# A change to a kernel

A Trainium2 kernel in Tile for eight cores. Each change is traced through the code before it is run; then its result is given, and at the end why.

## The inputs

From the reference program:

~~~python
kernel_name = 'mk_adj_preln_d1_adj_r2_a017d9'
_drawn_inputs = setup_float32
def setup_float32(seed: int=0):
    np.random.seed(seed)
    _w = jnp.asarray
    def _rec_inputs():
        import jax
        import jax.numpy as jnp
        _gk = jax.random.key(0)
        x = -0.0002928 + 1 * jax.random.normal(jax.random.fold_in(_gk, 1), (8192, 256), jnp.float32)
        _w = (1.0 + jnp.arange(8192, dtype=jnp.float32)) ** (-0.5)
        _w = _w / _w.mean()
        _pij = jnp.clip(0.000244141 * _w[:, None] * _w[None, :], 0.0, 1.0)
        _a = jax.random.uniform(jax.random.fold_in(_gk, 2), (8192, 8192)) < _pij
        _a = jnp.logical_or(_a, jnp.eye(8192, dtype=bool))
        _af = _a.astype(jnp.float32)
        _af = _af * jax.random.uniform(jax.random.fold_in(_gk, 3), (8192, 8192), jnp.float32, 0.05, 1)
        adj = _af
        return (x, adj)
    x, adj = _rec_inputs()
    def _L0_gnn_setup():
        import jax, jax.numpy as jnp
        import numpy as np
        EPS = 1e-08
        key = jax.random.key(0)
        k1, k2, k3, k4 = jax.random.split(key, 4)
        N, IN, OUT = (4096, 256, 256)
        x = jax.random.normal(k1, (N, IN), dtype=jnp.float32)
        adj = jax.random.uniform(k2, (N, N), dtype=jnp.float32)
        W = jax.random.normal(k3, (OUT, IN), dtype=jnp.float32) * (1.0 / np.sqrt(IN))
        b = jax.random.normal(k4, (OUT,), dtype=jnp.float32) * 0.01
        return {'x': x, 'adj': adj, 'W': W, 'b': b}
    _L0_gnn_all = _L0_gnn_setup()
    _L0_gnn_in = {k: v for k, v in _L0_gnn_all.items() if k in ('W', 'b')}
    del _L0_gnn_all
    return {'x': x, 'adj': adj, 'L0_gnn_W': _L0_gnn_in['W'], 'L0_gnn_b': _L0_gnn_in['b']}
def setup_float32(seed=0):
    import zlib
    import numpy as np
    out = dict(_drawn_inputs(seed))
    spreads = {}
    factors = {'L0_gnn_b': 7.393}
    for name, (base, spread) in spreads.items():
        noise = np.random.default_rng([zlib.crc32(name.encode()), seed]).standard_normal(out[name].shape)
        drawn = base * np.exp(spread * noise) if base else spread * noise
        out[name] = jnp.asarray(drawn.astype(out[name].dtype))
    for name, factor in factors.items():
        out[name] = (out[name] * factor).astype(out[name].dtype)
    return out
def setup_inputs():
    return {k: jnp.asarray(v).astype(jnp.bfloat16) for k, v in setup_float32(0).items()}
~~~

## The kernel

This version passes the check below.

~~~python
from concourse import mybir
import concourse.bass as bass
from concourse.masks import make_identity
from concourse.libnrt import ArmIdentity, PhysicalAddress
from concourse.replica_groups import get_dma_mask_from_physical
BF = mybir.dt.bfloat16
F32 = mybir.dt.float32
AF = mybir.ActivationFunctionType
ALU = mybir.AluOpType
ENG = mybir.EngineType
D = 256
NK = 8
NU = 16
GROUP = [list(range(8))]
ARMS = 128
PROMPT = (5, 6, 7, 8, 9)
NPE = 5
STEPS = [(u, None) for u in range(5)] + [(5, 0), (5, 1), (6, None), (7, 0), (7, 1), (8, 0), (9, 0), (8, 1), (9, 1),
                                         (10, None), (11, 0), (11, 1), (12, None), (13, 0), (13, 1), (14, None),
                                         (15, 0), (15, 1)]
FINAL = {u: s for s, (u, A) in enumerate(STEPS)}
PLACE = [(0, 0), (1, 0), (2, 0), (0, 0), (1, 0), (2, 0), (2, 1), (0, 0), (1, 0), (1, 1), (2, 0), (0, 0), (2, 1), (0, 1),
         (1, 0), (2, 0), (2, 1), (0, 0), (1, 0), (1, 1), (2, 0), (0, 0), (0, 1)]
DEFER = {4: 0, 6: 0}
SLOT = [0, 1, 2, 3, 4, 5, 6, 7, 8, 9, 10, 10, 11, 11, 11, 11]
PREP = {0: 0.9, 1: 0.6, 2: 0.3, 3: 0.6, 4: 0.3, 5: 0.6}
def input_shard_spec():
    rows = (("core_a", "core_b", "hbm"), None)
    return {"adj": rows, "x": rows}
def plan():
    load = [5.6, 9.2, 13.4, 17.3, 21.2, 23.5, 25.0, 28.9, 31.0, 32.7, 35.0, 36.9, 39.2, 41.5, 45.3, 47.5, 49.3, 53.0,
            54.9, 57.0, 60.8, 63.1, 64.7]
    t_z = [load[FINAL[u]] + (5.6 if u < NPE else 5.0 if u in PROMPT else 8.0) for u in range(NU)]
    t_z = [max(t_z[v] for v in range(NU) if SLOT[v] == SLOT[u]) for u in range(NU)]
    t_tr = {}
    for s, (u, A) in enumerate(STEPS):
        for half in range(2) if A is None else [A]:
            t_tr[u // 2, half] = load[s] + (2.8 if u < 2 else 1.7 if A == 0 else 2.3 if u < NPE else 3.5 if A is None else 3.5)
    events = [(load[FINAL[u]] + 0.95, 1.2, ("sum", u)) for u in range(NPE)]
    events += [(load[FINAL[u]] + 2.2, c, ("prep", u)) for u, c in PREP.items()]
    events.sort()
    todo = {m: list(range(NU)) for m in range(NK)}
    begun = set()
    items = [[] for _ in STEPS]
    t, s, c = 5.5, 0, 0.526
    while any(todo.values()):
        while s + 1 < len(STEPS) and load[s + 1] - 1.0 <= t and not any(e[2][1] <= STEPS[s][0] and FINAL[e[2][1]] <= s for e in events):
            s += 1
        if events and events[0][0] <= t + 0.5 * c:
            t0, cost, item = events.pop(0)
            items[s].append(item)
            t = max(t, t0) + cost
            continue
        best = None
        for m in range(NK):
            if not todo[m] or (m % 2 and m - 1 not in begun):
                continue
            u = todo[m][0]
            if t_tr[m, u // 8] > t or t_z[u] > t:
                continue
            left = len(todo[m]) if t < t_z[NU - 1] else 1000 - (m // 2 + 4 * (m % 2))
            if best is None or left > best[0]:
                best = (left, m, u)
        if best is None:
            if 0 < s <= FINAL[11]:
                items[s].append(None)
            t += 0.16
            continue
        _, m, u = best
        todo[m].pop(0)
        begun.add(m)
        items[s].append((m, u))
        t += c
    return items
def kernel(tc, ins, outs):
    nc = tc.nc
    adj, x, W, bvec = ins["adj"], ins["x"], ins["L0_gnn_W"], ins["L0_gnn_b"]
    out = outs[0]
    items = plan()
    pid = nc.sync.partition_id()
    phys = {ArmIdentity(k, n=ARMS).logical: k for k in range(ARMS)}
    with tc.sbuf_pool(name="res", bufs=1) as res, \
         tc.sbuf_pool(name="junkp", bufs=1) as junkp, \
         tc.sbuf_pool(name="work", bufs=2) as work, \
         tc.psum_pool(name="accp", bufs=1) as accp, \
         tc.psum_pool(name="psp", bufs=1) as psp, \
         tc.manual_schedule(engines={ENG.PE, ENG.DVE, ENG.Activation, ENG.SP, ENG.Pool}):
        prep_pool = tc.sbuf_pool(name="prep", bufs=1)
        prep = prep_pool.__enter__()
        adjT = [res.tile([128, 32, 128], F32, name=f"adjT{k}") for k in range(NK)]
        adjB = [t[:].bitcast(BF).rearrange("p b (i t) -> p b i t", t=2) for t in adjT]
        zr = [res.tile([128, 2, 2, D], BF, name=f"zr{u}") for u in range(NU)]
        natb = [res.tile([128, 2, 2048], BF, name=f"nat{i}") for i in range(3)]
        acc = [accp.tile([128, 2, D], F32, name=f"acc{m}") for m in range(4)]
        xh = [res.tile([128, 2, D], BF, name=f"x{h}") for h in range(4)]
        xs = [xh[k // 2][:, k % 2] for k in range(NK)]
        z0s = [res.tile([128, D], BF, name=f"z0_{k}") for k in range(NK)]
        dis = res.tile([128, NK], F32, name="dis")
        adj_q = adj[:, :].rearrange("i (a c) -> a i c", a=4)
        def load_step(s):
            (u, A), (j, half) = STEPS[s], PLACE[s]
            for I in range(2):
                rows = slice(64 * u + 32 * I, 64 * u + 32 * I + 32)
                if A is None:
                    for a in range(4):
                        nc.sync.dma_start(out=natb[j][32 * a:32 * a + 32, I], in_=adj[rows, 2048 * a:2048 * a + 2048])
                else:
                    for h in range(2):
                        c0, c1 = 1024 * h + 512 * A, 1024 * half + 512 * h
                        nc.sync.dma_start(out=natb[j][:, I, c1:c1 + 512], in_=adj_q[:, rows, c0:c0 + 512])
        x_v = x[:, :].rearrange("(h k p) d -> h p k d", p=128, k=2)
        w_nat = prep.tile([128, 2, D], BF, name="w_nat")
        b_bc = res.tile([128, D], BF, name="b_bc")
        nc.sync.dma_start(out=xh[0][:], in_=x_v[0])
        nc.scalar.dma_start(out=w_nat[:], in_=W[:, :].rearrange("(o p) d -> p o d", p=128))
        nc.scalar.dma_start(out=xh[1][:], in_=x_v[1])
        load_step(0)
        nc.sync.dma_start(out=xh[2][:], in_=x_v[2])
        load_step(1)
        nc.sync.dma_start(out=xh[3][:], in_=x_v[3])
        load_step(2)
        eps5 = res.tile([128, 1], F32, name="eps5")
        nc.vector.memset(eps5[:], 1e-5)
        eps8 = res.tile([128, 1], F32, name="eps8")
        nc.vector.memset(eps8[:], 1e-8)
        warm = res.tile([128, 1], F32, name="warm")
        nc.scalar.activation(warm[:], eps5[:], AF.Sqrt)
        ident = prep.tile([128, 128], BF, name="ident")
        make_identity(nc, ident[:])
        m32 = res.tile([128, 32], BF, name="m32")
        with nc.allow_low_precision(reason="zeros and ones"):
            nc.vector.tensor_reduce(m32[:], ident[:].rearrange("p (b i) -> p i b", b=4),
                                    axis=mybir.AxisListType.X, op=ALU.add)
        wT = prep.tile([128, 2, D], BF, name="wT")
        wps = psp.tile([128, 2, D], BF, name="tp")
        for ii in range(2):
            for o in range(2):
                nc.tensor.transpose(wps[:, ii, 128 * o:128 * o + 128], w_nat[:, o, 128 * ii:128 * ii + 128], ident[:])
        nc.scalar.copy(wT[:], wps[:])
        rstd = [res.tile([128, 2], F32, name=f"rstd{p}") for p in range(4)]
        mv = res.tile([128, 2, 2], F32, name="mv")
        st = res.tile([128, 2, 6], F32, name="st")
        nm = [res.tile([128, 2], F32, name=f"nm{p}") for p in range(4)]
        sv = [res.tile([128, 2], F32, name=f"sv{p}") for p in range(4)]
        ys, tps, yTs, zps = {}, {}, {}, {}
        def junk_act(n, rows=slice(0, 128)):
            return junkp.tile([128, 2048], mybir.dt.uint8, name="ja")[rows, 0:n]
        def prep_n(p, j):
            nc.scalar.activation(junk_act(D), xh[p][:, j], AF.Copy, scale=-1.0 / D, accum_out=nm[p][:, j:j + 1])
        def prep_v(p, j):
            nc.scalar.activation(junk_act(D), xh[p][:, j], AF.Square, bias=nm[p][:, j:j + 1],
                                 accum_out=sv[p][:, j:j + 1])
        def prep_q(p):
            nc.scalar.activation(rstd[p][:], sv[p][:], AF.Sqrt, bias=eps5[:], scale=1.0 / D)
        def prep_r(p):
            nc.vector.reciprocal(rstd[p][:], rstd[p][:])
        def prep_y(p, j):
            k = 2 * p + j
            ys[k] = prep.tile([128, D], BF, name="y", bufs=4)
            if p:
                nc.scalar.activation(ys[k][:], xs[k], AF.Relu, bias=nm[p][:, j:j + 1])
            else:
                nc.vector.tensor_scalar(ys[k][:], xs[k], mv[:, j, 0:1], 0.0, op0=ALU.subtract, op1=ALU.max)
        def prep_t(p):
            tp = tps[p] = psp.tile([128, 2, 2, 128], BF, name="tp")
            for j in range(2):
                for ii in range(2):
                    nc.tensor.transpose(tp[:, j, ii], ys[2 * p + j][:, 128 * ii:128 * ii + 128], ident[:])
        def prep_c(p):
            yTs[p] = prep.tile([128, 2, 2, 128], BF, name="yT")
            nc.scalar.copy(yTs[p][:], tps[p][:])
        def prep_m(p):
            zps[p] = psp.tile([128, 2, D], F32, name=f"zp{p % 2}")
            for j in range(2):
                for ii in range(2):
                    nc.tensor.matmul(zps[p][:, j], lhsT=yTs[p][:, j, ii], rhs=wT[:, ii], start=ii == 0, stop=ii == 1)
        def prep_z(k):
            nc.scalar.activation(z0s[k][:], zps[k // 2][:, k % 2], AF.Copy, scale=rstd[k // 2][:, k % 2:k % 2 + 1])
        for j in range(2):
            nc.vector.bn_stats(st[:, j], xs[j])
        for j in range(2):
            nc.vector.bn_aggr(mv[:, j], st[:, j])
        for j in range(2):
            prep_y(0, j)
        nc.scalar.activation(rstd[0][:], mv[:, :, 1], AF.Sqrt, bias=eps5[:], scale=1.0)
        prep_r(0)
        prep_t(0)
        prep_c(0)
        for j in range(2):
            prep_n(1, j)
            prep_v(1, j)
        for j in range(2):
            prep_y(1, j)
        dve_fill = {1: [(prep_r, 1)], 3: [(prep_r, 2)], 4: [(prep_r, 3)]}
        pe_fill = {0: [(prep_m, 0), (prep_t, 1)], 1: [(prep_m, 1)], 2: [(prep_t, 2)], 3: [(prep_m, 2)], 4: [(prep_t, 3)],
                   5: [(prep_m, 3)]}
        stats = {p: [(f, p, j) for f in (prep_n, prep_v) for j in range(2)] for p in range(2, 4)}
        relus = {p: [(prep_y, p, j) for j in range(2)] for p in range(2, 4)}
        act_fill = {0: [(prep_z, 1), (prep_q, 1), (prep_c, 1)], 1: stats[2] + relus[2] + [(prep_q, 2)],
                    2: [(prep_z, 2), (prep_z, 3), (prep_c, 2)] + stats[3],
                    3: relus[3] + [(prep_q, 3), (prep_z, 4), (prep_z, 5)], 4: [(prep_c, 3)], 9: [(prep_z, 6)],
                    11: [(prep_z, 7)]}
        parts = [res.tile([128, 2, 2], F32, name=f"parts{i}") for i in range(6)]
        for ps in parts:
            nc.gpsimd.memset(ps[:], 0.0)
        def run(table, u):
            for f, *args in table.get(u, []):
                f(*args)
        idle = acc[3][:, 0]
        started = [False] * NK
        def unit_product(m, u):
            bank = acc[m // 2]
            for b in range(2):
                for t in range(2):
                    st_ = (m % 2 == 0) and not started[m]
                    started[m] = True
                    nc.tensor.matmul(bank[:, m % 2], lhsT=adjB[m][:, 2 * u + b, :, t], rhs=zr[u][:, b, t],
                                     start=st_, stop=u == NU - 1 and b == 1 and t == 1, skip_group_check=True)
        gats = {}
        split = {u for u, A in STEPS if A is not None}
        def parts_of(u):
            return parts[u % 4] if u in split else parts[4 + u % 2]
        sqs = {}
        rs = psp.tile([128, D], F32, name="rs")
        deg5 = res.tile([128, 1], F32, name="deg5")
        def sum_rows(u):
            for c in range(0, 2048, D):
                for I in range(2):
                    r0 = 64 * (u % 2) + 32 * I
                    nc.tensor.matmul(rs[r0:r0 + 32], lhsT=m32[:], rhs=natb[PLACE[FINAL[u]][0]][:, I, c:c + D],
                                     start=c == 0, stop=c == 2048 - D, skip_group_check=True)
        def gather(u):
            ps = parts_of(u)
            gat = gats[u] = work.tile([32, 4, 4], F32, name="gat")
            eng = nc.vector if u in PROMPT else nc.gpsimd
            for q in range(4):
                eng.tensor_copy(gat[:, q], ps[32 * q:32 * q + 32].rearrange("p i j -> p (i j)"))
        def root(u):
            if u < NPE:
                rows = slice(64 * (u % 2), 64 * (u % 2) + 64)
                nc.scalar.activation(junk_act(D, rows), rs[rows], AF.Copy, accum_out=deg5[rows])
                sq = sqs[u] = work.tile([128, 1], F32, name="sq")
                nc.scalar.activation(sq[rows], deg5[rows], AF.Sqrt, bias=eps8[rows], scale=1.0)
            else:
                deg = work.tile([32, 2], F32, name="deg")
                nc.vector.tensor_reduce(deg[:], gats[u][:].rearrange("p q (i j) -> p i q j", i=2),
                                        axis=mybir.AxisListType.XY, op=ALU.add)
                sq = sqs[u] = work.tile([32, 2], F32, name="sq2")
                nc.scalar.activation(sq[:], deg[:], AF.Sqrt, bias=eps8[0:32], scale=1.0)
        def invert(u):
            k, b0 = u // 2, 64 * (u % 2)
            if u < NPE:
                nc.vector.reciprocal(dis[b0:b0 + 64, k:k + 1], sqs[u][b0:b0 + 64])
            else:
                for I in range(2):
                    nc.vector.reciprocal(dis[b0 + 32 * I:b0 + 32 * I + 32, k:k + 1], sqs[u][:, I:I + 1])
        with tc.collective(replica_groups=GROUP, shared_outs=[z[:] for z in zr], sems=SLOT[-1] + 2) as cc:
            sems = cc.sems
            def send(u):
                k, b0 = u // 2, 64 * (u % 2)
                z = z0s[k]
                nc.vector.tensor_scalar(z[b0:b0 + 64], z0s[k][b0:b0 + 64], dis[b0:b0 + 64, k:k + 1], None,
                                        op0=ALU.mult)
                for t in range(2):
                    n = cc.remote_dma_broadcast_einops(
                        zr[u][:, :, t], z[b0 + t:b0 + 64:2], remote_sem=sems[SLOT[u]], local_sem=sems[-1],
                        repeat="R (b q) f -> S (R q) b f", sizes=dict(q=16))
                if u == NU - 1 or SLOT[u] != SLOT[u + 1]:
                    mine = [v for v in range(NU) if SLOT[v] == SLOT[u]]
                    cc.wait_inc(sems[SLOT[u]], 2 * len(mine) * n, acquire=[zr[v][:] for v in mine])
            def freed_by(s):
                whole = STEPS[s][1] is None
                return max((FINAL[STEPS[r][0]] if STEPS[r][0] < NPE else r for r in range(s) if PLACE[r][0] == PLACE[s][0] and
                            (whole or STEPS[r][1] is None or PLACE[r] == PLACE[s])), default=-1)
            pending, loaded = None, 3
            for _ in range(10):
                nc.tensor.matmul(idle, lhsT=ident[:], rhs=xs[0], start=True, stop=True, skip_group_check=True)
            for s, (u, A) in enumerate(STEPS):
                k, h = u // 2, u % 2
                j, half = PLACE[s]
                nat, ps = natb[j], parts_of(u)
                def act_sum(I, i, c0, c1):
                    nc.scalar.activation(junk_act(c1 - c0), nat[:, I, c0:c1], AF.Copy, accum_out=ps[:, I, i:i + 1])
                def dve_sum(I, i, c0, c1):
                    jd = junkp.tile([128, 1024], BF, name="jd")
                    nc.vector.tensor_scalar(jd[:, 0:c1 - c0], nat[:, I, c0:c1], 1.0, None, op0=ALU.mult, op1=ALU.add,
                                            accum_out=ps[:, I, i:i + 1])
                def transpose(I):
                    n, c0, b0 = (32, 0, 0) if A is None else (16, 1024 * half, 16 * A)
                    src = nat[:, I, c0:c0 + 64 * n].bitcast(F32).rearrange("p (h b q) -> p b h q", h=2, q=16)
                    nc.vector.transpose(adjT[k][:, b0:b0 + n, 64 * h + 32 * I:64 * h + 32 * I + 32], src)
                final = s == FINAL[u]
                prompt = final and u in PROMPT
                c0 = 1024 * half
                if u < NPE:
                    for I in range(2):
                        transpose(I)
                        if not I:
                            run(dve_fill, u)
                elif A is None:
                    act_sum(0, 0, 0, 2048)
                    transpose(0)
                    if pending is not None:
                        root(pending)
                    act_sum(1, 0, 0, 1024)
                    dve_sum(1, 1, 1024, 2048)
                    if pending is not None:
                        invert(pending)
                        send(pending)
                    transpose(1)
                else:
                    act_sum(0, A, c0, c0 + 1024)
                    transpose(0)
                    if pending in DEFER:
                        invert(pending)
                        send(pending)
                    (dve_sum if A or u == 9 else act_sum)(1, A, c0, c0 + 1024)
                    if not prompt:
                        transpose(1)
                    if pending is not None and pending not in DEFER:
                        root(pending)
                        invert(pending)
                        send(pending)
                pending = None
                for item in items[s]:
                    if item is None:
                        nc.tensor.matmul(idle, lhsT=ident[:], rhs=wT[:, 0], start=True, stop=True, skip_group_check=True)
                    elif item[0] == "sum":
                        v = item[1]
                        sum_rows(v)
                        root(v)
                        if v == 0:
                            run(pe_fill, 0)
                            prep_z(0)
                        if v not in DEFER:
                            invert(v)
                            send(v)
                    elif item[0] == "prep":
                        if item[1]:
                            run(pe_fill, item[1])
                    elif s < len(STEPS) - 1:
                        unit_product(*item)
                if final:
                    run(act_fill, u)
                if u == 10 and final:
                    prep_pool.__exit__(None, None, None)
                    recv_pool = tc.sbuf_pool(name="recvp", bufs=1)
                    recvp = recv_pool.__enter__()
                    extra = [recvp.tile([128, 7, D], BF, name=f"extra{i}") for i in range(2)]
                if final and u >= NPE:
                    gather(u)
                if prompt:
                    root(u)
                    if A is not None:
                        transpose(1)
                    if u not in DEFER:
                        invert(u)
                        send(u)
                if final and (u in DEFER or u >= NPE and not prompt):
                    pending = u
                while loaded < len(STEPS) and freed_by(loaded) <= s:
                    load_step(loaded)
                    loaded += 1
                if s == len(STEPS) - 3:
                    nc.sync.dma_start(out=b_bc[:], in_=bvec[:].unsqueeze(0).to_broadcast([128, D]))
            root(NU - 1)
            invert(NU - 1)
            send(NU - 1)
            cc.wait_inc(sems[-1], 2 * NU * nc.gpsimd.remote_dma_broadcast_local_sem_inc, block_collective=True)
        for m in range(NK):
            nc.vector.tensor_tensor(out=xs[m], in0=xs[m], in1=b_bc[:], op=ALU.add)
        recv = [natb[m // 2][:, m % 2, 0:7 * D].rearrange("p (r f) -> p r f", r=7) for m in range(6)] \
            + [e[:] for e in extra]
        with tc.collective(replica_groups=GROUP, shared_outs=[n[:] for n in natb] + [e[:] for e in extra],
                           sems=NK + 1) as cc:
            sems = cc.sems
            done = [0] * NK
            for lst in items[:-1]:
                for item in lst:
                    if item and isinstance(item[0], int):
                        done[item[0]] += 1
            order = []
            for m, v in items[-1]:
                unit_product(m, v)
                done[m] += 1
                if done[m] == NU:
                    order.append(m)
                    nc.vector.scalar_tensor_tensor(out=xs[m], in0=acc[m // 2][:, m % 2], scalar=dis[:, m:m + 1],
                                                   in1=xs[m], op0=ALU.mult, op1=ALU.add)
            for arm in tc.SwitchCoreId([ENG.Pool], n=ARMS):
                rank = arm.logical % 8
                dst = phys[arm.logical - rank]
                pa_ = ArmIdentity(dst, n=ARMS).pa
                if rank:
                    for m in order:
                        mask = get_dma_mask_from_physical(int(arm), dst)
                        cc.remote_dma(recv[m][:, rank - 1], xs[m], remote_sem=sems[m], local_sem=sems[NK],
                                      pid=pa_.pnc, routing_id=pa_.rid, dma_engine_mask=mask)
                    cc.wait_inc(sems[NK], NK * bin(mask).count("1"), block_collective=True)
                else:
                    n = 0
                    for r in range(1, 8):
                        n += bin(get_dma_mask_from_physical(phys[arm.logical + r], int(arm))).count("1")
                    cc.wait_entry_barrier(synchronizes=[recv[order[0]]])
                    for m in order:
                        cc.wait_inc(sems[m], n, acquire=[recv[m]])
            out_v = out[:, :].rearrange("(r m p) d -> m p r d", r=8, m=NK)
            with tc.If(pid == 0):
                for m in order:
                    nc.sync.dma_start(out=out_v[m, :, 0], in_=xs[m])
                    nc.sync.dma_start(out=out_v[m, :, 1:8], in_=recv[m])
        recv_pool.__exit__(None, None, None)
~~~

## The check

Each version is built for the chip and then run in the instruction-level simulator with its race detector on. The run must end, and the outputs must be finite and agree with the reference within bounds. A version can fail by a data race, a semaphore race, a deadlock, NaN or inf, wrong values, a read of memory that it has not written, or a refusal by the build. The simulator fills memory that was never written with NaN and refuses most reads of bytes that still belong to an earlier tile. Tile gives a tile its slot at its first write; tiles of one tag take their slots in the order in which the code first writes them, while other ready work may be reordered; a deadlock over slots is found when the kernel is built.

## Change 1, to the kernel above

~~~diff
--- before.py
+++ after.py
@@ -13,8 +13,8 @@
 NU = 16
 GROUP = [list(range(8))]
 ARMS = 128
-PROMPT = (5, 6, 7, 8, 9)
-NPE = 5
+PROMPT = (6, 7, 8, 9)
+NPE = 6
 STEPS = [(u, None) for u in range(5)] + [(5, 0), (5, 1), (6, None), (7, 0), (7, 1), (8, 0), (9, 0), (8, 1), (9, 1),
                                          (10, None), (11, 0), (11, 1), (12, None), (13, 0), (13, 1), (14, None),
                                          (15, 0), (15, 1)]
@@ -297,6 +297,9 @@
                         transpose(I)
                         if not I:
                             run(dve_fill, u)
+                            if pending is not None:
+                                invert(pending)
+                                send(pending)
                 elif A is None:
                     act_sum(0, 0, 0, 2048)
                     transpose(0)
~~~

### Trace

1. Hunks, in order.
 - `PROMPT` loses 5 and `NPE` becomes 6. This touches `plan()` (times, a `("sum", 5)` event), the step branch, `root`, `invert`, `gather`, `freed_by`, PSUM tile `rs`, `deg5`, tags `sq`, `sq2`, `gat`, `deg`, and `parts[1]`.
 - The `u < NPE` branch gains `invert(pending)` and `send(pending)`, touching `dis`, `z0s`, `zr` and a slot semaphore.

2. Is unit 4 still sent exactly once? `DEFER` holds 4, so `("sum", 4)` runs `root(4)` only, and step 4 ends with `pending = 4`. Step 5 is (5, 0), now in the `u < NPE` branch, which never reaches the old `if pending in DEFER`. The new lines sit under `if not I`, so they run once, for I=0; then `pending = None` follows. In steps 0 to 4 pending is None. Sends stay at 16, as `2 * NU` expects. `root(4)` comes earlier: `plan()` holds s=4 while an event of a unit up to 4 remains, so sum 4 (22.15) lies in `items[4]`. Closed.

3. Where does sum 5 land? FINAL[5]=6, so its event is at 25.0+0.95=25.95. Prep 4 (23.4) pops first, then s reaches 6 once t is at least 24.0, and s=6 cannot be left while sum 5 or prep 5 (27.2) remains. Both are in `items[6]`, after both half loads were issued.

4. Does `sum_rows(5)` find a full row in the layout that the ones matrix expects? It reads `natb[2]`, columns 0 to 2047. Steps 5 and 6 have places (2,0) and (2,1). Step 5 writes 0:512 and 512:1024 from c0=0 and 1024; step 6 writes 1024:1536 and 1536:2048 from c0=512 and 1536. With `adj_q` the partition is 32a+i, the same as in a whole load. `m32` sums p mod 32, so all 8192 columns are counted once. The values are right.

5. Can step 10, place (2,0), overwrite half 0 first? `freed_by(10)` sees r=5 with u=5 < 6 and returns FINAL[5]=6. Load 10 is therefore written in the code after `items[6]`, behind the PE read. Step 12, place (2,1), has r=6, also 6. Load 6 itself was freed by step 2, so the PE's wait for it closes no cycle.

6. PSUM: `r0` is 64 and 96 for unit 5, two whole quadrants. `start=c == 0` clears bits over bank × written quadrants, as the Trainium skill's PSUM page states, so each 32-row group is independent. Unit 3's values there were read by `root(3)` earlier in the code, and Tile orders that same-tile reuse. The ones of `m32` live in `res`.

7. `root(5)` uses rows 64:128 of `rs`, `deg5`, `eps8` and a new `sq` tile (bufs=2). That slot belonged to `sq` of unit 3, whose reader `invert(3)` is long past. `invert(5)` takes `sqs[5][64:128]`, the shape just written, into `dis[64:128, 2]`. `z0s[2]` comes from `prep_z(2)` in `act_fill[2]`. `send(5)` follows immediately as 5 is not in DEFER. Does the end of step 6 send again? prompt is False, `gather` needs u >= 6, and pending stays None. No second send.

8. Removed pieces: unit 5's `act_sum`, `dve_sum` and `gather` filled `parts[1]`. Its next user, unit 9, writes all four columns itself. Both `transpose(I)` calls remain for A=0 and A=1, with n=16 and b0 0 or 16.

9. Do products precede their data? t_tr[2,0]=25.2 and t_tr[2,1]=27.3 fall at s>=5 and s>=6. t_z[5]=30.6, after sum 5's 25.95, so `send(5)` with its acquire precedes any read of `zr[5]`.

10. Does the changed plan put an idle matmul at steps 15 or 16, after `prep_pool.__exit__` frees `wT`? Work starting no earlier than 44.2: unit 8 for m=0..3 ends no earlier than 46.30; m=4, ready at 45.0, carries it to 46.83; unit 9 (46.5) for five m carries it to 49.46. m=5 is ready from 49.2 and its eight products reach 53.67, past 52.0 where s becomes 17. No `None` falls there. m=6 starts at s>=18, so idle writes to `acc[3]` also stay before it. Unit 15's products wait for 72.7, so every m ends in `items[-1]`.

11. Nothing found fails. The riskiest new access is the PE's read of both halves of `natb[2]` in `items[6]`; `FINAL[STEPS[r][0]] if STEPS[r][0] < NPE else r` closes it, and the added send closes the lost unit 4. The forecast is a pass.

Verdict before the run: it passes the check (chance of passing: 90 in 100).

### Result

The version passed the check.

## Why change 1 passed

A near version failed with a data race:

~~~text
concourse.bass_interp.WorkerRaceCondition: Worker process crashed during simulation: 1 (exit code 1), 6 (exit code 1), 7 (exit code 1)
Worker 1 raised bass_rust.RaceCondition: Single-core race (core 0)
WRITE(z0_2_153) without proper synchronization with prior op READ(z0_2_153) that updates collective_12_88 to 176, but this WRITE only waited on collective_12_88 >= 0. The prior op reads the source of core 0's remote-DMA group 11: 1 of 8 directions arrived; core 0 semaphore 106: arrival value 2, this WRITE is ordered after 0 (semaphore values counted in increments since the start of the program).
[cut]
~~~

From that version to this one:

~~~diff
--- before.py
+++ after.py
@@ -14,5 +14,5 @@
 GROUP = [list(range(8))]
 ARMS = 128
-PROMPT = (5, 6, 7, 8, 9)
+PROMPT = (6, 7, 8, 9)
 NPE = 6
 STEPS = [(u, None) for u in range(5)] + [(5, 0), (5, 1), (6, None), (7, 0), (7, 1), (8, 0), (9, 0), (8, 1), (9, 1),
~~~

The easiest break was sending unit 5 twice. With `NPE = 6` the event `("sum", 5)` lands in `items[6]` and runs `sum_rows(5)`, `root(5)`, `invert(5)` and `send(5)`, because 5 is not in `DEFER`. Step 6 then reaches `if prompt:`. Here `PROMPT = (6, 7, 8, 9)`, so `prompt = final and u in PROMPT` is false, and the block is skipped.

The near version kept 5 in `PROMPT`. Its step 6 ran `root(u)`, `transpose(1)`, `invert(u)` and `send(u)` again. The second `send(5)` scales `z[b0:b0 + 64]` in place, rows 64 to 127 of `z0s[2]`, while the first broadcast may still be reading them. The message names a WRITE of `z0_2` against a remote-DMA read of it. Units 0 to 4 issue ten broadcasts, so group 11 belongs to unit 5 whether counting starts at 0 or 1. Unit 4 uses rows 0 to 63. `z0s[2]` is otherwise written only by `prep_z(2)`, by `send(4)` and by the first `send(5)` ahead of its own broadcasts, all earlier in the code, so the second send is the writer.

The deciding rule comes from the message: a broadcast's source may be rewritten only once its read is known complete, for instance by a wait on its local semaphore (here `collective_12_88`). `send` waits on nothing of `sems[-1]`; that wait comes after all sends. The `cc.wait_inc` inside `send` only declares a count on the slot semaphore: it executes nothing itself and orders later accesses of the `zr` tiles in its `acquire`, not of `z0s`. In the kernel before change 1 unit 5 had no sum event, so its prompt block made the only send.

On a chip. No chip run of this version is shown, and a pass in the simulator leaves that open.

The trace in hindsight. The forecast was right. Step 7 decided it: it asked whether the end of step 6 "send again" and closed that with "prompt is False". Step 2 did the same for unit 4, whose only send is the added one. Two details are wrong without touching the verdict: step 2 says that the event of unit 4 runs `root(4)` only, but `sum_rows(4)` runs before it, and step 8 counts `gather` among the calls that filled `parts[1]`, which it only reads. The recount of the numbers agrees: sum 5 at 25.95, `freed_by(10)` and `freed_by(12)` both 6, `t_tr` 25.2 and 27.3, `t_z[5]` 30.6, and work in step 10 reaching 53.67, past 52.0. The last step ranked the read of `natb[2]` as riskiest; the near run points instead to the source of unit 5's broadcast. The pass settles, for the checker, the reuse of `wT` and of `natb[2]`.

To carry over. When a unit moves from one path to another by changing a bound, check every membership list that also selects a path, and count the sends per unit: a second in-place scaling rewrites the source of a broadcast still in flight.
